# A change to a kernel

A Trainium2 kernel in raw Bass. Each change is traced through the code before it is run; then its result is given, and at the end why.

## The inputs

From the reference program:

~~~python
kernel_name = 'mk_cond_seq_d2_seqx_r8_71e28d'
~~~

The reference program's inputs, by name, type and shape:

~~~text
x: float32 [4, 256, 256]
cond_2048: float32 [4, 256]
mask_1x1xSxS_ff0: float32 [1, 1, 256, 256]
L0_cond_W_ada: float32 [512, 256]
L0_cond_b_ada: float32 [512]
L0_cond_Wq: float32 [256, 256]
L0_cond_Wkd: float32 [64, 256]
L0_cond_Wku: float32 [64, 64]
L0_cond_Wvu: float32 [64, 64]
L0_cond_Wo: float32 [256, 256]
L1_cond_Wqkv: float32 [768, 256]
L1_cond_q_bias: float32 [256]
L1_cond_v_bias: float32 [256]
L1_cond_scale_mul_log: float32 [1, 16, 1, 1]
L1_cond_Wproj: float32 [256, 256]
L1_cond_bproj: float32 [256]
L1_cond_Wada: float32 [1536, 256]
L1_cond_bada: float32 [1536]
L1_cond_Wfc1: float32 [1024, 256]
L1_cond_bfc1: float32 [1024]
L1_cond_Wfc2: float32 [256, 1024]
L1_cond_bfc2: float32 [256]
~~~

## The kernel

This version passes the check below. Parts that the changes do not touch are left out, as marked.

~~~python
import concourse.bass as bass
from concourse import mybir
from contextlib import ExitStack
B, T, C = 4, 256, 256
P = 128
NT, NC = T // P, C // P
H, D, HKV = 16, 16, 4
GROUP = 4
NG = H // GROUP
HID = 4 * C
NF = HID // P
SLOT = 64
STACK = 3 * D
KVW = HKV * D
QK0 = C + KVW
W0 = C + 2 * KVW
NEG = -1e30
LOWEST = -3e38
LN0_EPS, LN1_EPS = 1e-5, 1e-6
ADA0, ADA1 = 4, 8
NADA = ADA0 + ADA1
SB = 0
TB, NTB = 2, 3
OB = 5
MB = 6
XB = 7
S_USES = (3, 4)
S_ALL = (S_USES[0] * NG, S_USES[1] * NG)
FILL_BLOCKS = (((0, 1), (2, 3), (8,), (4, 5), (6, 7), (12,)),
               ((0, 1), (8, 9), (2, 3), (10, 11), (4, 5), (12, 13), (6, 7), (14, 15)))
FILLS = (len(FILL_BLOCKS[0]), len(FILL_BLOCKS[1]))
FIRST_FILLS, FILLS_AHEAD = (3, 2), 5
QKV_USES = (2, 3)
GB = (2, 3, 4, 6)
SEQ_P = (13, 23, 3)
def build(nc, x, condT, w_adaT, w_ada1T, b_adaT, b_gamma, wqT, wkd, wkuvT, woT, wqkvT, q_bias, v_bias,
          scale_log, wprojT, bproj, wfc1T, bfc1T, wfc2T, bfc2, bias_q, bias_k, ident_d, rope_d, hide_q_d,
          hide_k_d, sel_d, out):
    f32, f32r, bf16 = mybir.dt.float32, mybir.dt.float32r, mybir.dt.bfloat16
    ALU, ACT, AX = mybir.AluOpType, mybir.ActivationFunctionType, mybir.AxisListType
    ctx = ExitStack()
    with ctx:
        def sb(name, shape, dt=f32):
            return ctx.enter_context(nc.sbuf_tensor(name, shape, dt))
        def sem(name):
            return ctx.enter_context(nc.semaphore(name))
# ... lines 47 to 87 left out
        sm = sb("sm", [P, H])
        xs = sb("xs", [P, B, NT, C])
        bg = sb("bg", [P, B, 2, C])
        ada_now = sb("ada_now", [P, NADA])
        stats = sb("stats", [P, NT, 6])
        mv = sb("mv", [P, NT, 2])
        wait_here = sb("wait_here", [P, 1])
        var_eps = sb("var_eps", [P, NT])
        rstd = sb("rstd", [P, NT])
        minus_half = sb("minus_half", [P, NT])
        xn = sb("xn", [P, NT, C])
        hT = sb("hT", [P, NC, T])
        qk = sb("qk", [P, NT, 2 * C])
        qk_a = sb("qk_a", [P, NT, 2 * C])
        qk_b = sb("qk_b", [P, NT, 2 * C])
        ss = sb("ss", [P, NT, 2 * H])
        nt_a = sb("nt_a", [P, NT, 2 * H])
        nt_b = sb("nt_b", [P, NT, 2 * H])
        rs = sb("rs", [P, NT, 2 * H])
# ... lines 107 to 120 left out
        ps = ctx.enter_context(nc.psum_tensor("ps", [P, 8, 512], f32))
# ... lines 122 to 126 left out
        x_first, x_rest = sem("x_first"), sem("x_rest")
        def per_layer(name, n=2):
            return [sem(f"{name}{L}") for L in range(n)]
        pre_seq, xn_ready, xnT_done = per_layer("pre_seq", 3), per_layer("xn_ready", 3), per_layer("xnT_done", 3)
        var_ready, rstd_ready, hT_ready = per_layer("var_ready", 3), per_layer("rstd_ready", 3), per_layer("hT_ready", 3)
        qkv_done, raw_ready, v_ready = per_layer("qkv_done"), per_layer("raw_ready"), per_layer("v_ready")
        biased_ready, squares_ready = sem("biased_ready"), sem("squares_ready")
        stack_ready = per_layer("stack_ready")
        fill_done, fill_ready = per_layer("fill_done"), per_layer("fill_ready")
        max_cut, den_ready = per_layer("max_cut"), per_layer("den_ready")
        s_done, max_done, m_ready = per_layer("s_done"), per_layer("max_done"), per_layer("m_ready")
# ... lines 138 to 141 left out
        proj_done, x_ready = per_layer("proj_done"), per_layer("x_ready")
# ... lines 143 to 145 left out
        COND_IN, CONSTS_IN, LATE_IN = 5 * 16, 11 * 16, 11 * 16
# ... lines 147 to 154 left out
        def _(sp):
            sp.dma_start(condT_sb[:], condT.rearrange("(k p) b -> p k b", p=P)).then_inc(cond_in, 16)
            sp.dma_start(xs[:, 0], x_v[0]).then_inc(x_first, 16)
            sp.dma_start(ident[:], ident_d).then_inc(consts_in, 16)
            sp.dma_start(w_ada_sb[:], wide(w_adaT)).then_inc(cond_in, 16)
# ... lines 160 to 174 left out
            with sp.Fori(0, B) as i:
                sp.wait_ge(y_ready, i * NT + NT)
                sp.dma_start(out_v[i], xs[:, i]).then_inc(y_stored, 16)
            sp.wait_ge(y_stored, B * 16)
        @block.gpsimd
        def _(pool):
            pool.memset(stack[:, :, :, STACK:SLOT], 0.0).then_inc(pads_set, 1)
            for v in vaug:
                pool.memset(v[:, :, :, D:2 * D], 1.0).then_inc(pads_set, 1)
            pool.memset(minus_half[:], -0.5).then_inc(pads_set, 1)
            pool.wait_ge(pads_set, 4)
            def prepare(u, L, before=None):
                pool.wait_ge(var_ready[L], u + 1)
                pool.tensor_tensor(rstd[:], var_eps[:], minus_half[:], ALU.pow).then_inc(rstd_ready[L], 1)
                if L > 0:
                    pool.wait_ge(xn_ready[L], u * NT + NT)
                    pool.tensor_tensor(xs[:, u], xs[:, u], bg[:, u, L - 1].unsqueeze(1).to_broadcast([P, NT, C]),
                                       ALU.add).then_inc(xb_ready[L], 1)
                if L == 1:
                    for t in range(NT):
                        pool.wait_ge(raw_ready[1], u * QKV_USES[1] + t + 1)
                        pool.tensor_tensor(qk[:, t, 0:C], qk[:, t, 0:C], qv_bias_sb[:, 0], ALU.add)\
                            .then_inc(biased_ready, 1)
                        pool.wait_ge(biased_ready, u * NT + t + 1)
                        pool.tensor_tensor(qk_a[:, t, :], qk[:, t, :], qk[:, t, :], ALU.mult).then_inc(squares_ready, 1)
                if L < 2:
                    pool.wait_ge(raw_ready[L], (u + 1) * QKV_USES[L])
                    if before is not None:
                        pool.wait_ge(av_done[before[0]], (before[1] + 1) * NG)
                    if L == 0:
                        v = vraw[:, :, 0:KVW].rearrange("p t (h d) -> p t h d", d=D)
                        pool.tensor_tensor(vaug[0][:, :, :, 0:D], v, vaug[0][:, :, :, D:2 * D], ALU.mult).then_inc(v_ready[0], 1)
                    else:
                        pool.tensor_tensor(vaug[1][:, :, :, 0:D], vraw[:].rearrange("p t (h d) -> p t h d", d=D),
                                           qv_bias_sb[:, 1].rearrange("p (h d) -> p h d", d=D).unsqueeze(1)
                                           .to_broadcast([P, NT, H, D]), ALU.add).then_inc(v_ready[1], 1)
            prepare(0, 0)
            pool.wait_ge(late_in, LATE_IN)
            pool.wait_ge(dve_setup, 13)
            for b in range(B):
                pool.tensor_tensor(bg[:, b], out_bias_sb[:], gamma[:, b], ALU.mult).then_inc(bg_ready, 1)
            with pool.Fori(0, B - 1) as i:
                prepare(i + 1, 0, (0, i))
            pool.wait_ge(bg_ready, B)
            prepare(0, 1, (0, B - 1))
            with pool.Fori(0, B - 1) as i:
                prepare(i + 1, 1, (1, i))
            prepare(0, 2)
            with pool.Fori(0, B - 1) as i:
                prepare(i + 1, 2)
        @block.scalar
        def _(act):
# ... lines 227 to 239 left out
            act.wait_ge(sm_min, 1)
            nc.scalar.activation(sm[:], sm_l[:], ACT.Exp).then_inc(sm_ready, 1)
            def modulate(u, L):
                act.wait_ge(xnT_done[L], u + 1)
                at_scale = (0, ADA0, ADA0 + 2)[L]
                at_shift = (2, ADA0 + 4, ADA0 + 6)[L]
                for c in range(NC):
                    nc.scalar.activation(hT[:, c, :], ps[:, XB, c * T:(c + 1) * T], ACT.Identity,
                                         bias=ada_now[:, at_shift + c:at_shift + c + 1],
                                         scale=ada_now[:, at_scale + c:at_scale + c + 1]).then_inc(hT_ready[L], 1)
            def take_qkv(u, L, n):
                if n == QKV_USES[L] - 1 or L == 0:
                    if not isinstance(u, int) or u > 0:
                        act.wait_ge(v_ready[L], u)
                    elif L == 1:
                        act.wait_ge(v_ready[0], B)
                act.wait_ge(qkv_done[L], u * QKV_USES[L] + n + 1)
                if L == 0:
                    nc.scalar.activation(vraw[:, n, 0:KVW], ps[:, XB, QK0:W0], ACT.Copy)
                    ins = nc.scalar.activation(qk[:, n, 0:QK0], ps[:, XB, 0:QK0], ACT.Copy)
                elif n < NT:
                    ins = nc.scalar.activation(qk[:, n, :], ps[:, XB, :], ACT.Copy)
                else:
                    ins = nc.scalar.activation(vraw[:].rearrange("p t c -> p (t c)"), ps[:, XB, :], ACT.Copy)
                ins.then_inc(raw_ready[L], 1)
            def take_fill(u, L, n):
                blocks = FILL_BLOCKS[L][n]
                act.wait_ge(fill_done[L], u * FILLS[L] + n + 1)
                nc.scalar.activation(qkT[:, blocks[0]:blocks[0] + len(blocks), :].rearrange("p j t -> p (j t)"),
                                     ps[:, XB, 0:len(blocks) * T], ACT.Copy).then_inc(fill_ready[L], 1)
            def prepare(u, L):
                modulate(u, L)
                for n in range(QKV_USES[L]):
                    take_qkv(u, L, n)
                for n in range(FILLS_AHEAD):
                    take_fill(u, L, n)
            def take_projected(i, L):
                act.wait_ge(oc_done[L], i + 1)
                nc.scalar.activation(oT[:].rearrange("p c t -> p (c t)"), ps[:, MB, :],
                                     ACT.Copy).then_inc(oc_ready[L], 1)
            def take_outputs(i, L, g):
                act.wait_ge(av_done[L], i * NG + g + 1)
                nc.scalar.activation(oT_raw[:, g % 2, :], ps[:, OB, 0:T], ACT.Copy).then_inc(oT_evac[L], 1)
            def attention(i, L, before, u, LN):
                cols = 3 * P if L == 0 else 2 * T
                width = 3 * P if L == 0 else T
                for g in range(NG):
                    act.wait_ge(mT_done[L], i * NG + g + 1)
                    nc.scalar.activation(mT[:, g % 2, 0:width], ps[0:2 * GROUP, MB, 0:width],
                                         ACT.Copy).then_inc(mT_ready[L], 1)
                    for j in range(GROUP):
                        n = GROUP * g + j
                        act.wait_ge(st_done[L], i * H + n + 1)
                        nc.scalar.activation(prob[:, g % 2, j, 0:cols], ps[:, TB + n % NTB, 0:cols], ACT.Exp,
                                             scale=D ** -0.5 if L == 0 else 1.0).then_inc(exp_done[L], 1)
                        if g == 0 and FILLS_AHEAD + j < FILLS[L]:
                            take_fill(i, L, FILLS_AHEAD + j)
                        if LN < 2 and (g, j) == (1, 0):
                            take_qkv(u, LN, 0)
                        if LN == 1 and (g, j) == (2, 1):
                            take_qkv(u, LN, 2)
                        if LN < 2 and g == NG - 1 and j >= GROUP - FIRST_FILLS[LN]:
                            take_fill(u, LN, j - GROUP + FIRST_FILLS[LN])
                    if g == 0:
                        modulate(u, LN)
                        if before is not None:
                            take_projected(before[1], before[0])
                    if g == 1 and LN < 2:
                        take_qkv(u, LN, 1)
                    if g >= 1:
                        take_outputs(i, L, g - 1)
                if LN < 2:
                    take_fill(u, LN, FIRST_FILLS[LN])
                    take_fill(u, LN, FIRST_FILLS[LN] + 1)
                take_outputs(i, L, NG - 1)
                if LN < 2:
                    for n in range(FIRST_FILLS[LN] + 2, FILLS_AHEAD):
                        take_fill(u, LN, n)
            def mlp(i, last):
                for f in range(NF):
                    act.wait_ge(fc1_done, i * NF + f + 1)
                    nc.scalar.activation(gT[:, f, :], ps[:, GB[f % len(GB)], 0:T], ACT.Gelu_apprx_tanh,
                                         bias=bfc1_sb[:, f:f + 1]).then_inc(gelu_done, 1)
                if not last:
                    modulate(i + 1, 2)
# ... lines 325 to 338 left out
        def _(dve):
            def chain(sem, u, per):
                n = [0]
                def step(ins):
                    n[0] += 1
                    ins.then_inc(sem, 1)
                    dve.wait_ge(sem, u * per + n[0])
                def finish():
                    assert n[0] == per, (sem, n[0], per)
                return step, finish
# ... lines 349 to 356 left out
            done(nc.vector.tensor_tensor(siluT[:], condT_sb[:], silu_r[:], ALU.mult))
            nc.vector.tensor_copy(silu_b[:], siluT[:].unsqueeze(3).to_broadcast([P, NC, B, P])).then_inc(silu_ready, 1)
            dve.wait_ge(consts_in, CONSTS_IN)
            nc.vector.tensor_copy(ident_b[:], ident[:]).then_inc(setup_dve, 1)
# ... lines 361 to 369 left out
            nc.vector.tensor_reduce(biased_rows[:], biased_f[:].rearrange("p a t k -> p (a t k)"), AX.X,
                                    ALU.add).then_inc(rows_counted, 1)
            dve.wait_ge(late_in, LATE_IN)
            nc.vector.tensor_scalar(sm_l[:], scale_sb[:], 4.605170185988092, None, ALU.min).then_inc(sm_min, 1)
            dve.wait_ge(setup_mm, 1)
            done(nc.vector.tensor_tensor(adaT[:], ps[:, 0, 0:NADA * B].rearrange("p (a b) -> p a b", b=B),
# ... lines 376 to 386 left out
            dve.wait_ge(count_done, 1)
            nc.vector.tensor_scalar(biased_flag[:], ps[0:1, 6, 0:1], 1.0, None, ALU.min).then_inc(flag_ready, 1)
            dve.wait_ge(sm_ready, 1)
            dve.wait_ge(pads_set, 4)
            def norm_stats(u, L, step):
                if L == 2 and not isinstance(u, int):
                    dve.wait_ge(hT_ready[2], u * NC)
                step(nc.vector.tensor_copy(ada_now[:], adaT[:, :, u]))
                if L > 0:
                    dve.wait_ge(x_ready[L - 1], u * NT + NT)
                for t in range(NT):
                    last = nc.vector.bn_stats(stats[:, t, :], xs[:, u, t, :])
                step(last)
                nc.vector.memset(wait_here[:], 0.0)
                for t in range(NT):
                    last = nc.vector.bn_aggr(mv[:, t, :], stats[:, t, :])
                step(last)
                nc.vector.tensor_scalar(var_eps[:], mv[:, :, 1], LN0_EPS if L == 0 else LN1_EPS, None,
                                        ALU.add).then_inc(var_ready[L], 1)
            def norm_apply(u, L):
                dve.wait_ge(rstd_ready[L], u + 1)
                for t in range(NT):
                    nc.vector.tensor_scalar(xn[:, t, :], xs[:, u, t, :], mv[:, t, 0:1], rstd[:, t:t + 1],
                                            ALU.subtract, ALU.mult).then_inc(xn_ready[L], 1)
            def put_stack(step, source, dst, hi2, lo_at):
                hi = dst(0)
                step(nc.vector.tensor_copy(hi.bitcast(f32r), source))
                nc.vector.tensor_copy(dst(hi2), hi)
                return nc.vector.tensor_tensor(dst(lo_at), source, hi, ALU.subtract)
            def slots(t, first, count):
                return lambda at: stack[:, t, first:first + count, at * D:(at + 1) * D]
            def rope_stack(u, t, step):
                nh = H + HKV
                dve.wait_ge(raw_ready[0], u * QKV_USES[0] + t + 1)
                xv = qk[:, t, 0:QK0].rearrange("p (h d) -> p h d", d=D)
                av = qk_a[:, t, 0:QK0].rearrange("p (h d) -> p h d", d=D)
                bv = qk_b[:, t, 0:QK0].rearrange("p (h d) -> p h d", d=D)
                cos = rope[:, t, 0, :].unsqueeze(1).to_broadcast([P, nh, D])
                nc.vector.tensor_tensor(av, xv, cos, ALU.mult)
                for lo, hi in ((0, D // 2), (D // 2, 0)):
                    sin = rope[:, t, 1, lo:lo + D // 2].unsqueeze(1).to_broadcast([P, nh, D // 2])
                    last = nc.vector.tensor_tensor(bv[:, :, lo:lo + D // 2], xv[:, :, hi:hi + D // 2], sin, ALU.mult)
                step(last)
                step(nc.vector.tensor_tensor(av, av, bv, ALU.add))
                for a in range(2):
                    src_q = qk_a[:, t, 0:C].rearrange("p (g a r d) -> p g a r d", a=2, r=4, d=D)[:, :, a]
                    dst_q = stack[:, t, 0:H, :].rearrange("p (g r a) s -> p g r a s", a=2, r=4)[:, :, :, a, :]
                    put_stack(step, src_q, lambda at: dst_q[:, :, :, at * D:(at + 1) * D], 2, 1)
                src_k = qk_a[:, t, C:QK0].rearrange("p (b a d) -> p b a d", a=2, d=D)
                dst_k = stack[:, t, H:2 * H, :].rearrange("p (b r) s -> p b r s", r=H // 2)[:, :, 0:2, :]
                put_stack(step, src_k, lambda at: dst_k[:, :, :, at * D:(at + 1) * D], 1, 2).then_inc(stack_ready[0], 1)
            def head_squares(u, t, step):
                dve.wait_ge(squares_ready, u * NT + t + 1)
                step(nc.vector.tensor_reduce(ss[:, t, :], qk_a[:, t, :].rearrange("p (h d) -> p h d", d=D),
                                             AX.X, ALU.add))
            def head_norms(step):
                i32 = mybir.dt.int32
                step(nc.vector.tensor_scalar(ss[:], ss[:], 1e-24, None, ALU.max))
                step(nc.vector.tensor_scalar(rs[:].bitcast(i32), ss[:].bitcast(i32), -0.5, float(0x5f3759df),
                                             ALU.mult, ALU.add))
                for _ in range(3):
                    step(nc.vector.scalar_tensor_tensor(nt_a[:], rs[:], -0.5, rs[:], ALU.mult, ALU.mult))
                    step(nc.vector.tensor_tensor(nt_b[:], nt_a[:], ss[:], ALU.mult))
                    step(nc.vector.scalar_tensor_tensor(rs[:], nt_b[:], 1.5, rs[:], ALU.add, ALU.mult))
                step(nc.vector.tensor_tensor(rs[:, :, 0:H], rs[:, :, 0:H],
                                             sm[:].unsqueeze(1).to_broadcast([P, NT, H]), ALU.mult))
            def norm_stack(t, step):
                step(nc.vector.tensor_tensor(
                    qk_b[:, t, :].rearrange("p (h d) -> p h d", d=D), qk[:, t, :].rearrange("p (h d) -> p h d", d=D),
                    rs[:, t, :].unsqueeze(2).to_broadcast([P, 2 * H, D]), ALU.mult))
                src_q = qk_b[:, t, 0:C].rearrange("p (h d) -> p h d", d=D)
                src_k = qk_b[:, t, C:2 * C].rearrange("p (h d) -> p h d", d=D)
                put_stack(step, src_q, slots(t, 0, H), 2, 1)
                put_stack(step, src_k, slots(t, H, H), 1, 2).then_inc(stack_ready[1], 1)
            def maxima(i, L, g, uses):
                for n in uses:
                    s = S_USES[L] * g + n
                    dve.wait_ge(s_done[L], i * S_ALL[L] + s + 1)
                    heads, t, nh = score_use(L, g, n)
                    nc.vector.tensor_reduce(negmax[:, heads:heads + nh, t],
                                            ps[:, SB + s % 2, :].rearrange("p (h k) -> p h k", h=nh),
                                            AX.X, ALU.max, negate=True).then_inc(max_done[L], 1)
            def cut_maxima(i, L, g):
                dve.wait_ge(max_done[L], i * S_ALL[L] + S_USES[L] * (g + 1))
                nm = negmax[:, GROUP * g:GROUP * (g + 1), :].rearrange("p h t -> p t h")
                nc.vector.tensor_copy(m_parts[:, g, :, :, 0].bitcast(f32r), nm).then_inc(max_cut[L], 1)
                dve.wait_ge(max_cut[L], i * NG + g + 1)
                nc.vector.tensor_tensor(m_parts[:, g, :, :, 1], nm, m_parts[:, g, :, :, 0],
                                        ALU.subtract).then_inc(m_ready[L], 1)
            def divide(i, L, g):
                dve.wait_ge(otr_done[L], i * NG + g + 1)
                ov = ps[:, MB, 0:2 * P].rearrange("p (t h s) -> p t h s", t=NT, h=GROUP)
                nc.vector.reciprocal(den[:], ov[:, :, :, D]).then_inc(den_ready[L], 1)
                dve.wait_ge(den_ready[L], i * NG + g + 1)
                for t in range(NT):
                    og = o[:, t, g * GROUP * D:(g + 1) * GROUP * D]
                    ogv, ovv = og.rearrange("p (h d) -> p h d", d=D), ov[:, t, :, 0:D]
                    dv = den[:, t, :].unsqueeze(2).to_broadcast([P, GROUP, D])
                    if L == 1:
                        ogv = og.rearrange("p (b a d) -> p a b d", a=2, d=D)
                        ovv = ovv.rearrange("p (a b) d -> p a b d", a=2)
                        dv = den[:, t, :].rearrange("p (a b) -> p a b", a=2).unsqueeze(3).to_broadcast([P, 2, 2, D])
                    last = nc.vector.tensor_tensor(ogv, ovv, dv, ALU.mult)
                last.then_inc(o_ready[L], 1)
            def residual(i, L):
                if L == 1:
                    dve.wait_ge(xb_ready[1], i + 1)
                dve.wait_ge(proj_done[L], i + 1)
                new = ps[:, OB, :].rearrange("p (t c) -> p t c", t=NT)
                if L == 1:
                    nc.vector.tensor_tensor(scaled[:], new, gamma[:, i, 0, :].unsqueeze(1).to_broadcast([P, NT, C]),
                                            ALU.mult).then_inc(scaled_ready[1], 1)
                    dve.wait_ge(scaled_ready[1], i + 1)
                    new = scaled[:]
                for t in range(NT):
                    nc.vector.tensor_tensor(xs[:, i, t, :], xs[:, i, t, :], new[:, t, :],
                                            ALU.add).then_inc(x_ready[L], 1)
            def prepare(u, L):
                step, finish = chain(pre_seq[L], u, SEQ_P[L])
                norm_stats(u, L, step)
                norm_apply(u, L)
                for t in range(NT):
                    rope_stack(u, t, step)
                finish()
            def attention(i, L, before, u, LN):
                pre, pre_finish = chain(pre_seq[LN], u, SEQ_P[LN])
                uses = S_USES[L]
                norm_stats(u, LN, pre)
                maxima(i, L, 1, range(0, 2))
                norm_apply(u, LN)
                maxima(i, L, 1, range(2, uses))
                cut_maxima(i, L, 1)
                if before is not None:
                    divide(before[1], before[0], NG - 1)
                maxima(i, L, 2, range(uses))
                cut_maxima(i, L, 2)
                if LN == 0:
                    rope_stack(u, 0, pre)
                if LN == 1:
                    head_squares(u, 0, pre)
                if before is not None:
                    residual(before[1], before[0])
                maxima(i, L, 3, range(uses))
                cut_maxima(i, L, 3)
                divide(i, L, 0)
                if LN == 0:
                    rope_stack(u, 1, pre)
                if LN == 1:
                    head_squares(u, 1, pre)
                    head_norms(pre)
                    norm_stack(0, pre)
                    norm_stack(1, pre)
                pre_finish()
                divide(i, L, 1)
                if LN < 2:
                    maxima(u, LN, 0, range(S_USES[LN]))
                    cut_maxima(u, LN, 0)
                divide(i, L, 2)
            def mlp(i, last):
                if not last:
                    pre, pre_finish = chain(pre_seq[2], i + 1, SEQ_P[2])
                    norm_stats(i + 1, 2, pre)
                    norm_apply(i + 1, 2)
                    pre_finish()
                dve.wait_ge(xb_ready[2], i + 1)
                for t in range(NT):
                    dve.wait_ge(fc2_done, i * NT + t + 1)
                    nc.vector.tensor_tensor(scaled[:, t, :], ps[:, SB + t, 0:C], gamma[:, i, 1, :], ALU.mult)\
                        .then_inc(scaled_ready[2], 1)
                    dve.wait_ge(scaled_ready[2], i * NT + t + 1)
                    nc.vector.tensor_tensor(xs[:, i, t, :], scaled[:, t, :], xs[:, i, t, :],
                                            ALU.add).then_inc(y_ready, 1)
            dve.wait_ge(x_first, 16)
            prepare(0, 0)
            maxima(0, 0, 0, range(S_USES[0]))
            cut_maxima(0, 0, 0)
            dve.wait_ge(x_rest, 16)
            attention(0, 0, None, 1, 0)
            with dve.Fori(1, B - 1) as i:
                attention(i, 0, (0, i - 1), i + 1, 0)
            attention(B - 1, 0, (0, B - 2), 0, 1)
# ... lines 568 to 570 left out
            attention(B - 1, 1, (1, B - 2), 0, 2)
            divide(B - 1, 1, NG - 1)
            residual(B - 1, 1)
            with dve.Fori(0, B - 1) as i:
                mlp(i, False)
            mlp(B - 1, True)
        @block.tensor
        def _(pe):
# ... lines 579 to 606 left out
            biased = nc.tensor.value_load(biased_flag[0:1, 0:1], min_val=0, max_val=1)
            def transposed_norm(u, L, before=None):
                if before is not None:
                    pe.wait_ge(fill_ready[before[0]], (before[1] + 1) * FILLS[before[0]])
                for t in range(NT):
                    pe.wait_ge(xn_ready[L], u * NT + t + 1)
                    for c in range(NC):
                        last = tr(ps[:, XB, c * T + t * P:c * T + (t + 1) * P], xn[:, t, c * P:(c + 1) * P], ident[:])
                last.then_inc(xnT_done[L], 1)
            def project_qkv(u, L, n):
                if n == 0:
                    pe.wait_ge(hT_ready[L], u * NC + NC)
                else:
                    pe.wait_ge(raw_ready[L], u * QKV_USES[L] + n)
                w = w0_sb if L == 0 else wqkv_sb
                if L == 0:
                    parts = ((n, 0, 0, W0),)
                elif n < NT:
                    parts = ((n, 0, 0, 2 * C),)
                else:
                    parts = tuple((t, t * C, 2 * C, 3 * C) for t in range(NT))
                for t, col, n0, n1 in parts:
                    for c in range(NC):
                        last = mm(ps[:, XB, col:col + n1 - n0], hT[:, c, t * P:(t + 1) * P], w[:, c, n0:n1],
                                  start=c == 0, stop=c == NC - 1)
                last.then_inc(qkv_done[L], 1)
            def transposed_stacks(u, L, n):
                if n == 0:
                    pe.wait_ge(stack_ready[L], u * NT + NT)
                    pe.wait_ge(raw_ready[L], (u + 1) * QKV_USES[L])
                else:
                    pe.wait_ge(fill_ready[L], u * FILLS[L] + n)
                for j, blk in enumerate(FILL_BLOCKS[L][n]):
                    for t in range(NT):
                        last = tr(ps[:, XB, j * T + t * P:j * T + (t + 1) * P],
                                  stack[:, t, 2 * blk:2 * blk + 2, :].rearrange("p h s -> p (h s)"), ident[:])
                last.then_inc(fill_done[L], 1)
            def place(L, h):
                h = head_at(L, h)
# ... lines 646 to 648 left out
            def scores(i, L, g, n, masked):
                s = S_USES[L] * g + n
                if n == 0:
                    pe.wait_ge(fill_ready[L], i * FILLS[L] + fills_for(L, g))
                if s >= 2 or not isinstance(i, int) or i > 0:
                    pe.wait_ge(max_done[L], i * S_ALL[L] + s - 1)
                elif L == 1:
                    pe.wait_ge(max_done[0], B * S_ALL[0])
                bank = ps[:, SB + s % 2, :]
                heads, t, nh = score_use(L, g, n)
                keys = P if L == 0 and t == 0 else T
                if L == 0:
                    hide = hide_q[:, 0:P] if t == 0 else hide_q[:, P:3 * P]
                    mm(bank, ident_b[:], hide.unsqueeze(1).to_broadcast([P, nh, keys]), start=True, stop=False)
                elif masked:
                    for j, part in enumerate((bias_hi, bias_lo)):
                        mm(bank, ident_r[:], part[:, 0, t, :].unsqueeze(1).to_broadcast([P, nh, keys]),
                           start=j == 0, stop=False)
                for j in range(nh):
                    qb, kb, half = place(L, heads + j)
                    last = mm(bank[:, j * keys:(j + 1) * keys],
                              qkT[half:half + STACK, qb, t * P:(t + 1) * P],
                              qkT[half:half + STACK, kb, 0:keys], start=not masked,
                              stop=not masked or j == nh - 1)
                last.then_inc(s_done[L], 1)
# ... lines 674 to 708 left out
            def outputs(i, L, g, before):
# ... lines 710 to 722 left out
                last.then_inc(av_done[L], 1)
            def transposed_outputs(i, L, g, after=None):
                pe.wait_ge(oT_evac[L], i * NG + g + 1)
                if g < 2:
                    pe.wait_ge(mT_ready[L], i * NG + g + 3)
                elif after is not None:
                    pe.wait_ge(mT_ready[after[0]], after[1] * NG + 1)
                else:
                    pe.wait_ge(o_ready[L], i * NG + g)
                for t in range(NT):
                    last = tr(ps[:, MB, t * P:(t + 1) * P], oT_raw[:, g % 2, t * P:(t + 1) * P], ident[:])
                last.then_inc(otr_done[L], 1)
            def prepare(u, L):
                transposed_norm(u, L)
                for n in range(QKV_USES[L]):
                    project_qkv(u, L, n)
                for n in range(FILLS_AHEAD):
                    transposed_stacks(u, L, n)
            def gathered_outputs(i, L):
                pe.wait_ge(o_ready[L], i * NG + NG)
                for c in range(NC):
                    for t in range(NT):
                        last = tr(ps[:, MB, c * T + t * P:c * T + (t + 1) * P], o[:, t, c * P:(c + 1) * P], ident[:])
                last.then_inc(oc_done[L], 1)
            def project_outputs(i, L):
                pe.wait_ge(oc_ready[L], i + 1)
                pe.wait_ge(oT_evac[L], i * NG + NG)
                w = wo_sb if L == 0 else wproj_sb
                for t in range(NT):
                    for c in range(NC):
                        last = mm(ps[:, OB, t * C:(t + 1) * C], oT[:, c, t * P:(t + 1) * P], w[:, c, :],
                                  start=c == 0, stop=c == NC - 1)
                last.then_inc(proj_done[L], 1)
            def attention(i, L, before, u, LN, masked=True, masked_next=True):
                uses = S_USES[L]
                for g in range(NG):
                    transposed_maxima(i, L, g, before)
                    if g + 1 < NG:
                        scores(i, L, g + 1, 0, masked)
                        scores(i, L, g + 1, 1, masked)
                    if g == 0 and before is not None:
                        transposed_outputs(before[1], before[0], NG - 1, (L, i))
                    if g >= 2:
                        transposed_outputs(i, L, g - 2)
                    for j in range(GROUP):
                        scores_T(i, L, g, j, masked)
                        if g + 1 < NG and 2 + j < uses:
                            scores(i, L, g + 1, 2 + j, masked)
                        if g == 0 and FILLS_AHEAD + j < FILLS[L]:
                            transposed_stacks(i, L, FILLS_AHEAD + j)
                        if LN < 2 and (g, j) == (1, 0):
                            project_qkv(u, LN, 0)
                        if LN == 1 and (g, j) == (2, 1):
                            project_qkv(u, LN, 2)
                        if LN < 2 and g == NG - 1 and j >= GROUP - FIRST_FILLS[LN]:
                            transposed_stacks(u, LN, j - GROUP + FIRST_FILLS[LN])
                    if g == 0:
                        transposed_norm(u, LN, (L, i))
                        if before is not None:
                            gathered_outputs(before[1], before[0])
                    if g == 1:
                        if before is not None:
                            project_outputs(before[1], before[0])
                        if LN < 2:
                            project_qkv(u, LN, 1)
                    if g >= 1:
                        outputs(i, L, g - 1, before)
                if LN < 2:
# ... lines 791 to 802 left out
            def mlp(i, last_one):
                pe.wait_ge(hT_ready[2], i * NC + NC)
                for f in range(NF):
                    if f >= len(GB):
                        pe.wait_ge(gelu_done, i * NF + f - len(GB) + 1)
                    for c in range(NC):
                        last = mm(ps[:, GB[f % len(GB)], 0:T], wfc1_sb[:, c, f * P:(f + 1) * P], hT[:, c, :],
                                  start=c == 0, stop=c == NC - 1)
                    last.then_inc(fc1_done, 1)
                if not last_one:
                    transposed_norm(i + 1, 2)
                else:
                    pe.wait_ge(scaled_ready[2], i * NT)
                for t in range(NT):
                    for f in range(NF):
                        if t == 0:
                            pe.wait_ge(gelu_done, i * NF + f + 1)
                        last = mm(ps[:, SB + t, 0:C], gT[:, f, t * P:(t + 1) * P], wfc2_sb[:, f, :],
                                  start=f == 0, stop=f == NF - 1)
                    last.then_inc(fc2_done, 1)
# ... lines 823 to 848 left out
def fills_for(L, g):
    return FILLS[0] // 2 * (1 + g // 2) if L == 0 else 2 * (g + 1)
def head_at(L, n):
    return n if L == 0 else n // GROUP * GROUP + (0, 2, 1, 3)[n % GROUP]
def kernel(x, cond_2048, mask_1x1xSxS_ff0, L0_cond_W_ada, L0_cond_b_ada, L0_cond_Wq, L0_cond_Wkd, L0_cond_Wku,
# ... lines 854 to 907 left out
    aps = {n: nc.dram_tensor("in_" + n, a.shape, mybir.dt.from_np(a.dtype), kind="ExternalInput").ap()
           for n, a in arrays.items()}
    out = nc.dram_tensor("out_0", (B, T, C), mybir.dt.float32, kind="ExternalOutput").ap()
# ... lines 911 to 914 left out
~~~

## The check

Each version is built for the chip and then run in the instruction-level simulator with its race detector on. The run must end, and the outputs must be finite and agree with the reference within bounds. A version can fail by a data race, a semaphore race, a deadlock, NaN or inf, wrong values, a read of memory that it has not written, or a refusal by the build. The simulator fills memory that was never written with NaN and refuses most reads of bytes that still belong to an earlier tile. The race detector takes semaphore waits and drains, with what follows from them, as order. Queue order serves between TensorE's matmuls and transposes, except in the row-tile case below; on another engine it does not order a compute instruction's write after an earlier compute instruction's read, whatever the distance. It also counts as data races, when nothing orders them, two engines on one PSUM bank and 32-partition quadrant, reads included; two matmuls from different row tiles of one tiling mode into one bank and quadrant; and two Pool instructions in which different Q7 cores both read or both write the same 16 partitions, the cores being counted from each operand's start partition. A wait on an engine's compute instruction covers its earlier compute instructions. Most reads of SBUF or PSUM bytes last written under another tensor's name are refused, padding included.

## Change 1, to the kernel above

~~~diff
--- before.py
+++ after.py
@@ -32,7 +32,7 @@
 FIRST_FILLS, FILLS_AHEAD = (3, 2), 5
 QKV_USES = (2, 3)
 GB = (2, 3, 4, 6)
-SEQ_P = (13, 23, 3)
+SEQ_P, SEQ_S = (11, 33, 1), 2
 def build(nc, x, condT, w_adaT, w_ada1T, b_adaT, b_gamma, wqT, wkd, wkuvT, woT, wqkvT, q_bias, v_bias,
           scale_log, wprojT, bproj, wfc1T, bfc1T, wfc2T, bfc2, bias_q, bias_k, ident_d, rope_d, hide_q_d,
           hide_k_d, sel_d, out):
@@ -91,9 +91,10 @@
         ada_now = sb("ada_now", [P, NADA])
         stats = sb("stats", [P, NT, 6])
         mv = sb("mv", [P, NT, 2])
+        mean = sb("mean", [P, B, NT])
         wait_here = sb("wait_here", [P, 1])
-        var_eps = sb("var_eps", [P, NT])
-        rstd = sb("rstd", [P, NT])
+        var_eps = sb("var_eps", [P, B, NT])
+        rstd = sb("rstd", [P, B, NT])
         minus_half = sb("minus_half", [P, NT])
         xn = sb("xn", [P, NT, C])
         hT = sb("hT", [P, NC, T])
@@ -127,7 +128,8 @@
         x_first, x_rest = sem("x_first"), sem("x_rest")
         def per_layer(name, n=2):
             return [sem(f"{name}{L}") for L in range(n)]
-        pre_seq, xn_ready, xnT_done = per_layer("pre_seq", 3), per_layer("xn_ready", 3), per_layer("xnT_done", 3)
+        stats_seq, pre_seq = per_layer("stats_seq", 3), per_layer("pre_seq", 3)
+        xn_ready, xnT_done = per_layer("xn_ready", 3), per_layer("xnT_done", 3)
         var_ready, rstd_ready, hT_ready = per_layer("var_ready", 3), per_layer("rstd_ready", 3), per_layer("hT_ready", 3)
         qkv_done, raw_ready, v_ready = per_layer("qkv_done"), per_layer("raw_ready"), per_layer("v_ready")
         biased_ready, squares_ready = sem("biased_ready"), sem("squares_ready")
@@ -183,9 +185,10 @@
                 pool.memset(v[:, :, :, D:2 * D], 1.0).then_inc(pads_set, 1)
             pool.memset(minus_half[:], -0.5).then_inc(pads_set, 1)
             pool.wait_ge(pads_set, 4)
+            def make_rstd(u, L):
+                pool.wait_ge(var_ready[L], u + 1)
+                pool.tensor_tensor(rstd[:, u], var_eps[:, u], minus_half[:], ALU.pow).then_inc(rstd_ready[L], 1)
             def prepare(u, L, before=None):
-                pool.wait_ge(var_ready[L], u + 1)
-                pool.tensor_tensor(rstd[:], var_eps[:], minus_half[:], ALU.pow).then_inc(rstd_ready[L], 1)
                 if L > 0:
                     pool.wait_ge(xn_ready[L], u * NT + NT)
                     pool.tensor_tensor(xs[:, u], xs[:, u], bg[:, u, L - 1].unsqueeze(1).to_broadcast([P, NT, C]),
@@ -208,18 +211,28 @@
                         pool.tensor_tensor(vaug[1][:, :, :, 0:D], vraw[:].rearrange("p t (h d) -> p t h d", d=D),
                                            qv_bias_sb[:, 1].rearrange("p (h d) -> p h d", d=D).unsqueeze(1)
                                            .to_broadcast([P, NT, H, D]), ALU.add).then_inc(v_ready[1], 1)
+            for b in range(B):
+                make_rstd(b, 0)
             prepare(0, 0)
             pool.wait_ge(late_in, LATE_IN)
             pool.wait_ge(dve_setup, 13)
             for b in range(B):
                 pool.tensor_tensor(bg[:, b], out_bias_sb[:], gamma[:, b], ALU.mult).then_inc(bg_ready, 1)
-            with pool.Fori(0, B - 1) as i:
+            prepare(1, 0, (0, 0))
+            with pool.Fori(1, B - 1) as i:
                 prepare(i + 1, 0, (0, i))
+                make_rstd(i - 1, 1)
             pool.wait_ge(bg_ready, B)
             prepare(0, 1, (0, B - 1))
-            with pool.Fori(0, B - 1) as i:
+            make_rstd(B - 2, 1)
+            prepare(1, 1, (1, 0))
+            make_rstd(B - 1, 1)
+            with pool.Fori(1, B - 1) as i:
                 prepare(i + 1, 1, (1, i))
+                make_rstd(i - 1, 2)
             prepare(0, 2)
+            make_rstd(B - 2, 2)
+            make_rstd(B - 1, 2)
             with pool.Fori(0, B - 1) as i:
                 prepare(i + 1, 2)
         @block.scalar
@@ -292,20 +305,22 @@
                         act.wait_ge(st_done[L], i * H + n + 1)
                         nc.scalar.activation(prob[:, g % 2, j, 0:cols], ps[:, TB + n % NTB, 0:cols], ACT.Exp,
                                              scale=D ** -0.5 if L == 0 else 1.0).then_inc(exp_done[L], 1)
-                        if g == 0 and FILLS_AHEAD + j < FILLS[L]:
-                            take_fill(i, L, FILLS_AHEAD + j)
+                        if (g, j) == (0, 0):
+                            modulate(u, LN)
+                        if (g, j) == (0, 1):
+                            take_fill(i, L, 5)
+                        if LN < 2 and (g, j) == (0, 3):
+                            take_qkv(u, LN, 0)
                         if LN < 2 and (g, j) == (1, 0):
-                            take_qkv(u, LN, 0)
+                            take_qkv(u, LN, 1)
+                        if L == 1 and g == 1 and j >= 2:
+                            take_fill(i, L, 4 + j)
                         if LN == 1 and (g, j) == (2, 1):
                             take_qkv(u, LN, 2)
                         if LN < 2 and g == NG - 1 and j >= GROUP - FIRST_FILLS[LN]:
                             take_fill(u, LN, j - GROUP + FIRST_FILLS[LN])
-                    if g == 0:
-                        modulate(u, LN)
-                        if before is not None:
-                            take_projected(before[1], before[0])
-                    if g == 1 and LN < 2:
-                        take_qkv(u, LN, 1)
+                    if g == 0 and before is not None:
+                        take_projected(before[1], before[0])
                     if g >= 1:
                         take_outputs(i, L, g - 1)
                 if LN < 2:
@@ -388,25 +403,29 @@
             nc.vector.tensor_scalar(biased_flag[:], ps[0:1, 6, 0:1], 1.0, None, ALU.min).then_inc(flag_ready, 1)
             dve.wait_ge(sm_ready, 1)
             dve.wait_ge(pads_set, 4)
-            def norm_stats(u, L, step):
+            def norm_stats(u, L):
+                step, finish = chain(stats_seq[L], u, SEQ_S)
+                if L > 0:
+                    dve.wait_ge(x_ready[L - 1], u * NT + NT)
+                nc.vector.memset(wait_here[:], 0.0)
+                for t in range(NT):
+                    last = nc.vector.bn_stats(stats[:, t, :], xs[:, u, t, :])
+                step(last)
+                nc.vector.memset(wait_here[:], 0.0)
+                for t in range(NT):
+                    last = nc.vector.bn_aggr(mv[:, t, :], stats[:, t, :])
+                step(last)
+                nc.vector.tensor_copy(mean[:, u], mv[:, :, 0])
+                nc.vector.tensor_scalar(var_eps[:, u], mv[:, :, 1], LN0_EPS if L == 0 else LN1_EPS, None,
+                                        ALU.add).then_inc(var_ready[L], 1)
+                finish()
+            def norm_apply(u, L, step):
                 if L == 2 and not isinstance(u, int):
                     dve.wait_ge(hT_ready[2], u * NC)
                 step(nc.vector.tensor_copy(ada_now[:], adaT[:, :, u]))
-                if L > 0:
-                    dve.wait_ge(x_ready[L - 1], u * NT + NT)
-                for t in range(NT):
-                    last = nc.vector.bn_stats(stats[:, t, :], xs[:, u, t, :])
-                step(last)
-                nc.vector.memset(wait_here[:], 0.0)
-                for t in range(NT):
-                    last = nc.vector.bn_aggr(mv[:, t, :], stats[:, t, :])
-                step(last)
-                nc.vector.tensor_scalar(var_eps[:], mv[:, :, 1], LN0_EPS if L == 0 else LN1_EPS, None,
-                                        ALU.add).then_inc(var_ready[L], 1)
-            def norm_apply(u, L):
                 dve.wait_ge(rstd_ready[L], u + 1)
                 for t in range(NT):
-                    nc.vector.tensor_scalar(xn[:, t, :], xs[:, u, t, :], mv[:, t, 0:1], rstd[:, t:t + 1],
+                    nc.vector.tensor_scalar(xn[:, t, :], xs[:, u, t, :], mean[:, u, t:t + 1], rstd[:, u, t:t + 1],
                                             ALU.subtract, ALU.mult).then_inc(xn_ready[L], 1)
             def put_stack(step, source, dst, hi2, lo_at):
                 hi = dst(0)
@@ -439,17 +458,16 @@
                 dve.wait_ge(squares_ready, u * NT + t + 1)
                 step(nc.vector.tensor_reduce(ss[:, t, :], qk_a[:, t, :].rearrange("p (h d) -> p h d", d=D),
                                              AX.X, ALU.add))
-            def head_norms(step):
+            def head_norms(t, step):
                 i32 = mybir.dt.int32
-                step(nc.vector.tensor_scalar(ss[:], ss[:], 1e-24, None, ALU.max))
-                step(nc.vector.tensor_scalar(rs[:].bitcast(i32), ss[:].bitcast(i32), -0.5, float(0x5f3759df),
+                step(nc.vector.tensor_scalar(ss[:, t], ss[:, t], 1e-24, None, ALU.max))
+                step(nc.vector.tensor_scalar(rs[:, t].bitcast(i32), ss[:, t].bitcast(i32), -0.5, float(0x5f3759df),
                                              ALU.mult, ALU.add))
                 for _ in range(3):
-                    step(nc.vector.scalar_tensor_tensor(nt_a[:], rs[:], -0.5, rs[:], ALU.mult, ALU.mult))
-                    step(nc.vector.tensor_tensor(nt_b[:], nt_a[:], ss[:], ALU.mult))
-                    step(nc.vector.scalar_tensor_tensor(rs[:], nt_b[:], 1.5, rs[:], ALU.add, ALU.mult))
-                step(nc.vector.tensor_tensor(rs[:, :, 0:H], rs[:, :, 0:H],
-                                             sm[:].unsqueeze(1).to_broadcast([P, NT, H]), ALU.mult))
+                    step(nc.vector.scalar_tensor_tensor(nt_a[:, t], rs[:, t], -0.5, rs[:, t], ALU.mult, ALU.mult))
+                    step(nc.vector.tensor_tensor(nt_b[:, t], nt_a[:, t], ss[:, t], ALU.mult))
+                    step(nc.vector.scalar_tensor_tensor(rs[:, t], nt_b[:, t], 1.5, rs[:, t], ALU.add, ALU.mult))
+                step(nc.vector.tensor_tensor(rs[:, t, 0:H], rs[:, t, 0:H], sm[:], ALU.mult))
             def norm_stack(t, step):
                 step(nc.vector.tensor_tensor(
                     qk_b[:, t, :].rearrange("p (h d) -> p h d", d=D), qk[:, t, :].rearrange("p (h d) -> p h d", d=D),
@@ -503,29 +521,29 @@
                                             ALU.add).then_inc(x_ready[L], 1)
             def prepare(u, L):
                 step, finish = chain(pre_seq[L], u, SEQ_P[L])
-                norm_stats(u, L, step)
-                norm_apply(u, L)
+                norm_apply(u, L, step)
                 for t in range(NT):
                     rope_stack(u, t, step)
                 finish()
             def attention(i, L, before, u, LN):
                 pre, pre_finish = chain(pre_seq[LN], u, SEQ_P[LN])
                 uses = S_USES[L]
-                norm_stats(u, LN, pre)
-                maxima(i, L, 1, range(0, 2))
-                norm_apply(u, LN)
-                maxima(i, L, 1, range(2, uses))
+                norm_apply(u, LN, pre)
+                maxima(i, L, 1, range(uses))
                 cut_maxima(i, L, 1)
                 if before is not None:
                     divide(before[1], before[0], NG - 1)
                 maxima(i, L, 2, range(uses))
                 cut_maxima(i, L, 2)
+                if before is not None:
+                    residual(before[1], before[0])
+                dve.wait_ge(fill_done[L], (i + 1) * FILLS[L])
                 if LN == 0:
                     rope_stack(u, 0, pre)
                 if LN == 1:
                     head_squares(u, 0, pre)
-                if before is not None:
-                    residual(before[1], before[0])
+                    head_norms(0, pre)
+                    norm_stack(0, pre)
                 maxima(i, L, 3, range(uses))
                 cut_maxima(i, L, 3)
                 divide(i, L, 0)
@@ -533,8 +551,7 @@
                     rope_stack(u, 1, pre)
                 if LN == 1:
                     head_squares(u, 1, pre)
-                    head_norms(pre)
-                    norm_stack(0, pre)
+                    head_norms(1, pre)
                     norm_stack(1, pre)
                 pre_finish()
                 divide(i, L, 1)
@@ -542,11 +559,12 @@
                     maxima(u, LN, 0, range(S_USES[LN]))
                     cut_maxima(u, LN, 0)
                 divide(i, L, 2)
+                if before is not None:
+                    norm_stats(before[1], before[0] + 1)
             def mlp(i, last):
                 if not last:
                     pre, pre_finish = chain(pre_seq[2], i + 1, SEQ_P[2])
-                    norm_stats(i + 1, 2, pre)
-                    norm_apply(i + 1, 2)
+                    norm_apply(i + 1, 2, pre)
                     pre_finish()
                 dve.wait_ge(xb_ready[2], i + 1)
                 for t in range(NT):
@@ -557,10 +575,13 @@
                     nc.vector.tensor_tensor(xs[:, i, t, :], scaled[:, t, :], xs[:, i, t, :],
                                             ALU.add).then_inc(y_ready, 1)
             dve.wait_ge(x_first, 16)
+            norm_stats(0, 0)
             prepare(0, 0)
             maxima(0, 0, 0, range(S_USES[0]))
             cut_maxima(0, 0, 0)
             dve.wait_ge(x_rest, 16)
+            for b in range(1, B):
+                norm_stats(b, 0)
             attention(0, 0, None, 1, 0)
             with dve.Fori(1, B - 1) as i:
                 attention(i, 0, (0, i - 1), i + 1, 0)
@@ -571,6 +592,7 @@
             attention(B - 1, 1, (1, B - 2), 0, 2)
             divide(B - 1, 1, NG - 1)
             residual(B - 1, 1)
+            norm_stats(B - 1, 2)
             with dve.Fori(0, B - 1) as i:
                 mlp(i, False)
             mlp(B - 1, True)
@@ -607,17 +629,20 @@
             biased = nc.tensor.value_load(biased_flag[0:1, 0:1], min_val=0, max_val=1)
             def transposed_norm(u, L, before=None):
                 if before is not None:
-                    pe.wait_ge(fill_ready[before[0]], (before[1] + 1) * FILLS[before[0]])
+                    pe.wait_ge(fill_ready[before[0]], before[1] * FILLS[before[0]] + FILLS_AHEAD)
                 for t in range(NT):
                     pe.wait_ge(xn_ready[L], u * NT + t + 1)
                     for c in range(NC):
                         last = tr(ps[:, XB, c * T + t * P:c * T + (t + 1) * P], xn[:, t, c * P:(c + 1) * P], ident[:])
                 last.then_inc(xnT_done[L], 1)
-            def project_qkv(u, L, n):
+            def project_qkv(u, L, n, before=None):
                 if n == 0:
                     pe.wait_ge(hT_ready[L], u * NC + NC)
-                else:
+                if n > 0:
                     pe.wait_ge(raw_ready[L], u * QKV_USES[L] + n)
+                if n != 1 and before is not None:
+                    fills = min(FILLS[before[0]], FILLS_AHEAD + 1 if n == 0 else FILLS[1])
+                    pe.wait_ge(fill_ready[before[0]], before[1] * FILLS[before[0]] + fills)
                 w = w0_sb if L == 0 else wqkv_sb
                 if L == 0:
                     parts = ((n, 0, 0, W0),)
@@ -630,10 +655,15 @@
                         last = mm(ps[:, XB, col:col + n1 - n0], hT[:, c, t * P:(t + 1) * P], w[:, c, n0:n1],
                                   start=c == 0, stop=c == NC - 1)
                 last.then_inc(qkv_done[L], 1)
-            def transposed_stacks(u, L, n):
+            def transposed_stacks(u, L, n, after=None):
                 if n == 0:
                     pe.wait_ge(stack_ready[L], u * NT + NT)
+                if n == 0:
                     pe.wait_ge(raw_ready[L], (u + 1) * QKV_USES[L])
+                elif n == FILLS_AHEAD:
+                    pe.wait_ge(hT_ready[after[0]], after[1] * NC + NC)
+                elif n == FILLS_AHEAD + 1 and after[0] < 2:
+                    pe.wait_ge(raw_ready[after[0]], after[1] * QKV_USES[after[0]] + NT)
                 else:
                     pe.wait_ge(fill_ready[L], u * FILLS[L] + n)
                 for j, blk in enumerate(FILL_BLOCKS[L][n]):
@@ -760,6 +790,8 @@
                     if g + 1 < NG:
                         scores(i, L, g + 1, 0, masked)
                         scores(i, L, g + 1, 1, masked)
+                    if g == 0:
+                        transposed_norm(u, LN, (L, i))
                     if g == 0 and before is not None:
                         transposed_outputs(before[1], before[0], NG - 1, (L, i))
                     if g >= 2:
@@ -768,23 +800,22 @@
                         scores_T(i, L, g, j, masked)
                         if g + 1 < NG and 2 + j < uses:
                             scores(i, L, g + 1, 2 + j, masked)
-                        if g == 0 and FILLS_AHEAD + j < FILLS[L]:
-                            transposed_stacks(i, L, FILLS_AHEAD + j)
+                        if (g, j) == (0, 1):
+                            transposed_stacks(i, L, 5, (LN, u))
+                        if LN < 2 and (g, j) == (0, 3):
+                            project_qkv(u, LN, 0, (L, i))
                         if LN < 2 and (g, j) == (1, 0):
-                            project_qkv(u, LN, 0)
+                            project_qkv(u, LN, 1, (L, i))
+                        if (g, j) == (1, 1) and before is not None:
+                            project_outputs(before[1], before[0])
+                        if L == 1 and g == 1 and j >= 2:
+                            transposed_stacks(i, L, 4 + j, (LN, u))
                         if LN == 1 and (g, j) == (2, 1):
-                            project_qkv(u, LN, 2)
+                            project_qkv(u, LN, 2, (L, i))
                         if LN < 2 and g == NG - 1 and j >= GROUP - FIRST_FILLS[LN]:
                             transposed_stacks(u, LN, j - GROUP + FIRST_FILLS[LN])
-                    if g == 0:
-                        transposed_norm(u, LN, (L, i))
-                        if before is not None:
-                            gathered_outputs(before[1], before[0])
-                    if g == 1:
-                        if before is not None:
-                            project_outputs(before[1], before[0])
-                        if LN < 2:
-                            project_qkv(u, LN, 1)
+                    if g == 0 and before is not None:
+                        gathered_outputs(before[1], before[0])
                     if g >= 1:
                         outputs(i, L, g - 1, before)
                 if LN < 2:
~~~

### Trace

1. Hunks in order.
- `SEQ_P` becomes (11, 33, 1) and `SEQ_S = 2` is new.
- `mean` is new. `var_eps` and `rstd` gain a B axis.
- Semaphores `stats_seq0..2` are new.
- Pool: `make_rstd` is split from `prepare`, and its calls are spread out.
- ACT: `modulate` and `take_qkv` 0 and 1 move earlier, and `take_fill` for fills 5 to 7 moves later (bank XB).
- DVE: `norm_stats` is split off, with its own chain. `norm_apply` now carries the `ada_now` copy. `head_norms` and `norm_stack` run per t. `residual` moves up. A wait on `fill_done` is added. `norm_stats(before[1], before[0] + 1)` ends each attention whose `before` is not None.
- PE: `transposed_norm` moves up, fills and projections on XB are reordered with new waits, and `project_outputs` (bank OB) moves to (1,1).

2. Do the chain counts match? Layer 0: `ada_now` 1, plus per t two rope steps and three `put_stack` steps, so 1 + 2·5 = 11. Layer 1: 1 + 2·(1 + 12 + 3) = 33, where `head_norms` has 2 + 9 + 1 steps. Layer 2: 1. `norm_stats` steps twice. The asserts in `finish` hold.

3. Is each stats unit made once and in order? For layer 0, `norm_stats(0, 0)` runs and then b = 1..3 after `x_rest`. For layer 1, `before` = (0,0), (0,1), (0,2) gives stats 0, 1, 2 in attentions 1, 2, 3 of layer 0. Unit 3 belongs to the first layer-1 attention, whose call is left out; the ACT/DVE pattern implies `before` = (0,3). For layer 2, units 0, 1, 2 come likewise and `norm_stats(B - 1, 2)` is explicit. `var_ready[L] >= u + 1` therefore counts correctly.

4. Who orders the new tiles? `mean[:, u]` is written by a copy with no increment of its own. The following `tensor_scalar` increments `var_ready`, which covers it. Pool waits on that and increments `rstd_ready`, and DVE waits `rstd_ready[L], u + 1` before reading. That closes read-after-write for both `mean` and `rstd`. Pool overwrites `rstd[:, 0]` for layer 1 only after `var_ready[1] >= 1`, later than `norm_apply(0, 0)`. DVE rewrites `var_eps[:, u]` after having waited on the previous layer's `rstd_ready`. `mv` is rewritten after the next `bn_stats` step wait, which covers both earlier readers. The two `wait_here` memsets are separated by step waits.

5. Can Pool's new order deadlock? At the start it needs `var_ready[0]` up to 4. DVE reaches `norm_stats(3, 0)` after `maxima(0, 0, 0)`. That needs `raw_ready`, fills and scores, and `take_qkv(0, 0, n)` waits on no `v_ready`, so nothing there needs Pool's `prepare(0, 0)`.
Middle: i = 1 runs `prepare(2, 0, (0, 1))`, with `av_done[0] >= 8`, then `make_rstd(0, 1)`, with stats at the end of attention(1,0). It is needed only at attention(3,0). `rstd` (1,1) comes after stats at the end of attention(2,0) and is needed in the next layer. (2,1) is ready before attention(1,1), and (3,1) before attention(2,1).
Last: (0,2) follows attention(1,1) and is needed at attention(3,1). `make_rstd(3, 2)` needs only the explicit final stats.
Squares for u = 3 in attention(2,1) sit behind `make_rstd(0, 2)`, whose stats ended attention(1,1). No cycle appears.

6. XB bank order, L = LN = 1. PE: `transposed_norm` waits `fill_ready >= 8i + 5`. Fill 5 waits `hT_ready >= 2u + 2`. Projection 0 waits `fill_ready >= 8i + 6`. Projection 1 waits `raw_ready >= 3u + 1`. Fill 6 waits `raw_ready >= 3u + 2`. Fill 7 waits `fill_ready >= 8i + 7`. Projection 2 waits `fill_ready >= 8i + 8`. The next fill 0 waits `raw_ready >= 3(u + 1)`. Each is exactly the evacuation of the previous user, and ACT takes them in the same order.
L = 0: fill 5 is last (6 fills), and `min(6, 8)` gives 6. LN = 2: fill 6 falls to `fill_ready >= 8i + 6`. Before the MLP's first transpose of unit 1, scores of g = 3 have waited `fills_for(1, 3)` = 8.

7. Are fills in time for scores? g = 2 scores start at g = 1 and need 6, and fill 5 is at (0,1). g = 3 scores start at g = 2 and need 8, with fills 6 and 7 at (1,2) and (1,3).

8. Does DVE's `fill_done[L] >= (i + 1) * FILLS[L]` cycle? Before it DVE has finished maxima 2 and `residual`. Scores 2 are issued by (1,1) and `project_outputs` at (1,1). PE then reaches (1,3) needing only ACT: exp, `take_qkv` 1 and `take_fill` 6. `outputs(i, L, 0, before)` follows. The wait also protects `stack` from the moved fills while `norm_stack(0)` or `rope_stack` overwrites it.

9. Moved readers and writers. `ada_now` and `xn` for u are overwritten after DVE has waited on raw or squares results of the previous unit, which follow its modulation. Layer 2 keeps `hT_ready[2], u * NC`. `qk` for u is overwritten by ACT at (0,3) only after `xnT_done(u)`, which follows DVE's use of unit i. That DVE use waited `squares_ready`, so Pool's reads are also covered.

10. `project_outputs` at (1,1): `oc_ready` comes from ACT at the end of g = 0, fed by `gathered_outputs`. Its `o_ready` comes from `divide(before, 3)` after cut 1. `oT_evac` guards OB against the previous group. The wait inside `outputs` is left out. `residual` precedes `divide(i, L, 0)`, so `proj_done` still protects `o`.

11. `xs`: `norm_stats` waits `x_ready[L - 1]` for `2u + 2`, and Pool's bias add waits `xn_ready`, which follows the stats. `residual(u, 1)` waits `xb_ready[1]`. These accesses stay ordered.

12. Operand legality: `mean[:, u, t:t + 1]` and `rstd[:, u, t:t + 1]` are fp32 `[P, 1]` scalars in SBUF, sharing one dtype as the Trainium skill's VectorE page requires. With a loop variable u their addresses become register-held, where the earlier ones were static; `ada_now` elsewhere avoids just such an operand on ACT. The Trainium skill does not say that it is barred, and no printed line settles the builder's behaviour. In `head_norms`, `rs[:, t, 0:H]` and `sm[:]` are both [128, 16]. SBUF growth is about 80 bytes a partition, and three semaphores are added.

13. Weighing: no printed line gives a race, cycle or wrong count. The riskiest new access is the register-addressed scalar read of `mean` and `rstd`. Its ordering is closed by `dve.wait_ge(rstd_ready[L], u + 1)`; its acceptance by the build is the residual doubt, along with the left-out PE code. The forecast is a pass, with a build refusal as the main alternative.

Verdict before the run: it passes the check (chance of passing: 73 in 100).

### Result

The version passed the check.

## Why change 1 passed

A near version failed with a data race:

~~~text
RaceCondition: Single-core race (core 0)
WRITE(var_eps) without proper synchronization with prior op READ(var_eps) which is Pool instruction #21, but this WRITE is only synchronized with Pool instructions through #20.
Prior Instruction I-137 :  PL TensorTensor out=[dt.float32@rstd_set:R[Pool_tmp_144][[8, 128], [1, 2]]] in=[dt.float32@var_eps_set:[[2, 128], [1, 2]], dt.float32@minus_half_set:[[2, 128], [1, 2]]] op=AluOpType.pow  update:S[rstd_ready1]++1
[cut]
~~~

From that version to this one:

~~~diff
--- before.py
+++ after.py
@@ -94,5 +94,5 @@
         mean = sb("mean", [P, B, NT])
         wait_here = sb("wait_here", [P, 1])
-        var_eps = sb("var_eps", [P, NT])
+        var_eps = sb("var_eps", [P, B, NT])
         rstd = sb("rstd", [P, B, NT])
         minus_half = sb("minus_half", [P, NT])
@@ -188,5 +188,5 @@
             def make_rstd(u, L):
                 pool.wait_ge(var_ready[L], u + 1)
-                pool.tensor_tensor(rstd[:, u], var_eps[:], minus_half[:], ALU.pow).then_inc(rstd_ready[L], 1)
+                pool.tensor_tensor(rstd[:, u], var_eps[:, u], minus_half[:], ALU.pow).then_inc(rstd_ready[L], 1)
             def prepare(u, L, before=None):
                 if L > 0:
@@ -408,6 +408,4 @@
                 if L > 0:
                     dve.wait_ge(x_ready[L - 1], u * NT + NT)
-                elif u > 0:
-                    dve.wait_ge(rstd_ready[0], u)
                 nc.vector.memset(wait_here[:], 0.0)
                 for t in range(NT):
@@ -419,5 +417,5 @@
                 step(last)
                 nc.vector.tensor_copy(mean[:, u], mv[:, :, 0])
-                nc.vector.tensor_scalar(var_eps[:], mv[:, :, 1], LN0_EPS if L == 0 else LN1_EPS, None,
+                nc.vector.tensor_scalar(var_eps[:, u], mv[:, :, 1], LN0_EPS if L == 0 else LN1_EPS, None,
                                         ALU.add).then_inc(var_ready[L], 1)
                 finish()
~~~

`norm_stats` for a later unit can now run before Pool's `make_rstd` has read the earlier unit's values. In the near version, every unit shared `var_eps[:]`. Its only guard inside `norm_stats` was `dve.wait_ge(rstd_ready[0], u)` under `elif u > 0`, so layers 1 and 2 had none there. The message names the unprotected pair: a WRITE of `var_eps` and Pool's `pow` I-137, which updates `rstd_ready1`. Its register-held `rstd` output fits only `make_rstd(i - 1, 1)` in the Pool loop. The only printed line that writes `var_eps` is the `tensor_scalar` in `norm_stats` on DVE; the call is likely the next `norm_stats(before[1], before[0] + 1)`. By then, DVE's waits reach Pool only through #20.

The passing version writes and reads `var_eps[:, u]`, so different units no longer share bytes. The same slice is rewritten only by the next layer. Before that, DVE has passed `dve.wait_ge(rstd_ready[L], u + 1)` in `norm_apply(u, L)`, and that increment sits on the `pow` that reads the slice. The layer-0 wait could therefore go. Read-after-write is held by `pool.wait_ge(var_ready[L], u + 1)`.

The deciding rule comes from the check's statement and the message: a write needs semaphore order after another engine's earlier read. The Trainium skill agrees that engines run in parallel and synchronize only through semaphores.

The trace in hindsight. The forecast was right. Step 4 decided it: `var_eps[:, u]` is rewritten after DVE "waited on the previous layer's `rstd_ready`". The near run shows this was the live danger, while step 13 ranked the register-addressed scalar reads first. Recounted: 11, 33 and 1 chain steps; 80 bytes of growth (32 + 24 + 24); three new semaphores. The result settles step 12's doubt for the build and the simulator: `mean[:, u, t:t + 1]` with a loop variable is accepted. Whether it behaves so on a chip is not run. Step 3 inferred unit 3's layer-1 stats from left-out lines, and steps 8 and 10 lean on PE code that is partly left out (`scores_T`, `outputs`).

To carry over. When a producer is moved ahead so that several units are in flight, check each handoff buffer for a wait on the previous read in every layer, or for one slice per unit whose reuse a later wait already covers.
